# A change to a kernel

A Trainium2 kernel in Tile. Each change is traced through the code before it is run; then its result is given, and at the end why.

## The inputs

The reference program's inputs, by name, type and shape:

~~~text
L0_attn_x: float32 [8, 512, 128]
L0_attn_w_qkv: float32 [384, 128]
L0_attn_w_out: float32 [128, 128]
L0_ffn_ln1_g: float32 [128]
L0_ffn_ln1_b: float32 [128]
L0_ffn_ln2_g: float32 [128]
L0_ffn_ln2_b: float32 [128]
L0_ffn_w_qkv: float32 [128, 384]
L0_ffn_w_o: float32 [128, 128]
L0_ffn_w_gate: float32 [128, 8]
L0_ffn_w1: float32 [8, 128, 512]
L0_ffn_b1: float32 [8, 512]
L0_ffn_w2: float32 [8, 512, 128]
L0_ffn_b2: float32 [8, 128]
~~~

## The kernel

This version passes the check below. Parts that the changes do not touch are left out, as marked.

~~~python
from collections import deque
from contextlib import ExitStack
import concourse.bass as bass
import concourse.tile as tile
from concourse import mybir
from concourse.masks import make_identity
from concourse._compat import with_exitstack
F32 = mybir.dt.float32
I32 = mybir.dt.int32
BF16 = mybir.dt.bfloat16
AF = mybir.ActivationFunctionType
ALU = mybir.AluOpType
AX = mybir.AxisListType
PSUM = bass.MemoryType.PSUM
P = 128
B, S, D = 8, 512, 128
NT = S // P
H, HD = 16, 8
R = 4
HP = 32
E, F = 8, 512
NF = F // P
EPS = 1e-5
NEG = -1e30
SCALE = HD ** -0.5
PHASES = ((0, 7), (7, 8))
RS = B * S + P
ROW = D + 2
NOWHERE = 1 << 20
IN_ORDER = {getattr(mybir.EngineType, e) for e in ("PE", "Activation", "DVE", "Pool")}
AHEAD = 8
LAT = {"PE": 0.21, "ACT": 0.08, "DVE": 0.08, "POOL": 0.08, "SP": 2.5}
OVER = {"ACT": 0.11, "DVE": 0.085, "POOL": 0.05, "SP": 0.0}
TURN = 0.11
SWITCH = {"rf": 0.2, "fr": 0.14, "ff": 0.09}
AHEAD_OF = 5.2
PAIR, ONE = "pair", "one"
AHEAD_MOST = 60.0
LAG_B = 3.8
C_LATE = 3.6
C_FIRST = -2.7
CLOSE = True
LENT = 13
DRAIN, DRAIN_LATE = 0.32, 0.1
RUN = 4.6
class Res:
    def __init__(self, items):
        self.items = list(items)
        self.free = [(0.0, i) for i in range(len(self.items))]
        self.lent = None
    def lend(self, item):
        self.lent = len(self.items)
        self.items.append(item)
        self.free.append((0.0, self.lent))
    def choice(self, op):
        return sorted(f for f in self.free if not (op.late and f[1] == self.lent))
class Banks:
    def __init__(self, tile, n):
        self.tile, self.at = tile, [0.0] * n
    def start(self, t, pairs, ones):
        for s in sorted({t} | {a for a in self.at if a is not None and a > t}):
            if self.choose(s, pairs, ones) is not None:
                return s
        return None
    def choose(self, t, pairs, ones):
        free = [a is not None and a <= t for a in self.at]
        got = []
        for _ in range(pairs):
            i = next((i for i in range(0, len(free), 2) if free[i] and free[i + 1]), None)
            if i is None:
                return None
            free[i] = free[i + 1] = False
            got.append((i, 2))
        for _ in range(ones):
            can = [i for i in range(len(free)) if free[i]]
            if not can:
                return None
            i = min(can, key=lambda i: (free[i ^ 1], i))
            free[i] = False
            got.append((i, 1))
        return got
class Op:
    def __init__(self, eng, dur, fn, deps, due, acq, rel, lane):
        self.eng, self.dur, self.fn, self.due, self.lane = eng, dur, fn, due, lane
        self.acq, self.rel = acq, rel
        self.outs, self.wait, self.ready, self.cont, self.done, self.shape, self.late = [], 0, 0.0, False, False, None, False
        for d in deps:
            if d is not None:
                self.wait += 1
                d.outs.append(self)
class Schedule:
    def __init__(self, banks):
        self.ops, self.held, self.banks = [], {}, banks
    def add(self, eng, dur, fn, deps=(), due=0.0, acq=(), rel=(), lane=None):
        op = Op(eng, dur, fn, deps, due, acq, rel, lane)
        self.ops.append(op)
        return op
    def starts(self, op):
# ... lines 99 to 104 left out
        for res, _ in op.acq:
# ... lines 106 to 112 left out
    def run(self):
# ... lines 114 to 116 left out
        todo = {e: [] for e in LAT}
        left = len(self.ops)
        self.rows = sorted((o for o in self.ops if o.lane is not None), key=lambda o: o.due)
        for op in self.ops:
            if op.wait == 0:
                todo[op.eng].append(op)
        while left:
            best = None
# ... lines 125 to 136 left out
            for o in todo["PE"]:
# ... lines 138 to 142 left out
                if o.lane is None:
                    full.append((max(s, max(lane) + (
                        SWITCH["rf"] if mode == "row" else SWITCH["ff"] * (shape != o.shape))), o))
                else:
                    rows.append((max(s, lane[o.lane] + (SWITCH["fr"] if mode == "full" else 0.0)), o))
            pick = None
            if rows:
# ... lines 150 to 184 left out
            if banks:
                pairs = sum(res is PAIR for res, _ in o.acq)
                for key, (i, n) in zip(banks, self.banks.choose(t, pairs, len(banks) - pairs)):
                    self.held[key] = (n, i)
                    self.banks.at[i : i + n] = [None for _ in range(n)]
# ... lines 190 to 198 left out
            if o.eng == "PE":
# ... lines 200 to 203 left out
                else:
                    if mode == "full":
                        lane = [lane[0] + SWITCH["fr"], lane[1] + SWITCH["fr"]]
                    lane[o.lane] = o.end
                    mode = "row"
# ... lines 209 to 211 left out
            for key in o.rel:
# ... lines 213 to 215 left out
                else:
                    res.free.append((o.end + LAT[o.eng], i))
            for d in o.outs:
                d.wait -= 1
                same = d.eng == o.eng and o.eng in ("DVE", "ACT", "POOL") or (
                    o.eng == "PE" and d.eng == "PE" and o.lane == d.lane)
                d.ready = max(d.ready, o.end + (0.035 * (o.eng != "PE") if same else LAT[o.eng]))
                if d.wait == 0:
                    todo[d.eng].append(d)
            self.span = o.end
    def __getitem__(self, key):
        res, i = self.held[key]
        if isinstance(res, int):
            return self.banks.tile[:, i : i + res] if res > 1 else self.banks.tile[:, i]
        return res.items[i]
# ... lines 231 to 249 left out
):
    nc = tc.nc
    cp = ctx.enter_context(tc.tile_pool(name="const", bufs=1))
    keep = ctx.enter_context(tc.tile_pool(name="keep", bufs=1))
    ps = ctx.enter_context(tc.tile_pool(name="ps", bufs=1, space=PSUM))
    dram = ctx.enter_context(tc.tile_pool(name="dram", bufs=1, space=bass.MemoryType.DRAM))
    psum = ps.tile([P, 8, 512], F32, name="psum")
    w1_sb = keep.tile([P, E * F], F32, name="w1_sb")
# ... lines 258 to 262 left out
    warm = cp.tile([P, 1], F32, name="warm")
    nc.vector.memset(warm, 0.0)
    nc.scalar.activation(warm, warm, AF.Exp)
    ident = cp.tile([P, P], F32, name="ident")
    make_identity(nc, ident)
    masks = cp.tile([P, 2, 4, P], BF16, name="masks")
    eye = cp.tile([P, 4, HP], BF16, name="eye")
    with tc.tile_pool(name="mload", bufs=1) as ml:
        mask_f = ml.tile([P, 2, 4, P], F32, name="mask_f")
        eye_f = ml.tile([P, 4, HP], F32, name="eye_f")
# ... lines 273 to 292 left out
    GT, LT = 0, 1
    kmask = cp.tile([P, 4], F32, name="kmask")
# ... lines 295 to 297 left out
    augp = cp.tile([P, 4], F32, name="augp")
# ... lines 299 to 301 left out
    aug = cp.tile([P, 4], F32, name="aug")
    nc.vector.tensor_scalar(aug, augp, -1.0, None, ALU.mult)
    def aug_of(v):
        return (v + 2) % 4
    rev = cp.tile([P, NT, E], F32, name="rev")
    ebase = cp.tile([P, NT, E], F32, name="ebase")
# ... lines 308 to 310 left out
    nhalf = cp.tile([P, NT], F32, name="nhalf")
    nc.gpsimd.memset(nhalf, -0.5)
    ones = cp.tile([P, P], F32, name="ones")
    nc.gpsimd.memset(ones, 1.0)
    before = cp.tile([P, P], F32, name="before")
# ... lines 316 to 319 left out
    NBMAX = max((b1_ - b0_) * 2 * NT + E - 1 for b0_, b1_ in PHASES)
    iot = cp.tile([P, NBMAX], I32, name="iot")
    nc.gpsimd.iota(iot, pattern=[[1, NBMAX]], base=0, channel_multiplier=0)
    blockno = cp.tile([P, NBMAX], F32, name="blockno")
    nc.vector.tensor_copy(blockno, iot)
    iop = cp.tile([P, 1], I32, name="iop")
    nc.gpsimd.iota(iop, pattern=[[0, 1]], base=0, channel_multiplier=1)
    part = cp.tile([P, 1], F32, name="part")
    nc.vector.tensor_copy(part, iop)
    upto = cp.tile([P, E, E], F32, name="upto")
# ... lines 330 to 334 left out
    blank = cp.tile([P, ROW], F32, name="blank")
# ... lines 336 to 339 left out
    rows = cp.tile([4, P], F32, name="rows")
# ... lines 341 to 344 left out
    lnp = cp.tile([P, 4], F32, name="lnp")
    nc.vector.tensor_copy(lnp, pr[:, 0:4])
    b1_sb = cp.tile([E, F], F32, name="b1_sb")
    nc.scalar.dma_start(b1_sb, b1)
    wg_sb = cp.tile([P, E], F32, name="wg_sb")
    nc.scalar.dma_start(wg_sb, w_gate)
    w_in = [cp.tile([P, 3, D], F32, name=f"w_in{L}") for L in range(2)]
    wo = [cp.tile([P, D], F32, name=f"wo{L}") for L in range(2)]
# ... lines 353 to 358 left out
    w2_sb = keep.tile([P, E * NF * D], F32, name="w2_sb")
    xsum_d = dram.tile([B, S, D], F32, name="xsum_d")
    xs_d, ys_d = [], []
    for i, (b0_, b1_) in enumerate(PHASES):
        xs_d.append(dram.tile([E * RS + P, ROW], F32, name=f"xs{i}"))
        ys_d.append(dram.tile([(b1_ - b0_) * S * 2, D], F32, name=f"ys{i}"))
# ... lines 365 to 367 left out
    def scatter(kind, i, dst, index, src, rows):
        inst = nc.gpsimd.indirect_dma_start(
            dst, bass.IndirectOffsetOnAxis(ap=index, axis=0), src, None,
            bounds_check=rows - 1, oob_is_err=False,
        ).ins
        done = (scattered if kind == "xs" else returned)[i]
        tc.declare_no_dep(inst, group=f"{kind}{i}", reason="distinct rows")
        tc.add_to_no_dep_group(f"{kind}{i}", inst)
        done.append(inst)
    def after_all(inst, done):
        for d in done:
            tc.add_manual_dep(
                inst.ins, d.name,
                mybir.DependencyInfo(mybir.DependencyClass.Sync, mybir.DependencyReason.DATA),
                reason="reads rows that any of them wrote",
            )
    with tc.tile_pool(name="att", bufs=2) as ap, tc.tile_pool(
        name="moe", bufs=2
    ) as mp, tc.manual_schedule(engines=IN_ORDER):
        vbuf = []
        for i in range(2):
            t = ap.tile([P, NT, R, 4, HP], F32, name=f"vbuf{i}", bufs=1)
# ... lines 390 to 395 left out
        for vp in range(2):
            t = ap.tile([P, NT, P], F32, name=f"mxbuf{vp}", bufs=1)
            nc.gpsimd.memset(t, 0.0)
            mxbuf.append(t)
            t = ap.tile([P, 22, 2 * R], F32, name=f"mabuf{vp}", bufs=1)
# ... lines 401 to 403 left out
        add = sch.add
        BIG, SMALL = PAIR, ONE
        PT = [
            Res([ap.tile([P, R, 512], F32, name=f"p{i}_{n}", bufs=1) for n in range(k)])
# ... lines 408 to 411 left out
        def tags(n):
            return Res([None] * n)
        XIN, X1, XH, ACTT, QC, KV = tags(4), tags(4), tags(2), tags(2), tags(3), tags(3)
        VB, OSB, QM, OH, RT, XS, ROWT = (
            tags(2), tags(2), tags(2), tags(3), tags(1), tags(1), tags(2)
        )
        MX, MA = [tags(1) for _ in range(2)], [tags(1) for _ in range(2)]
        xin, x1, actT, osb, qc, kv, vb = {}, {}, {}, {}, {}, {}, {}
        got = {}
# ... lines 421 to 425 left out
        DUR = (30.0, 40.0)
        begin, t = [], 0.0
        for L, _ in sets:
            begin.append(t)
            t += DUR[L]
        END = t
        def transposes(bank, src):
            for t in range(NT):
                nc.tensor.transpose(bank[:, t * P : (t + 1) * P], src[t], ident)
        def norm(key, src, dst, after, due, gap, acq=(), rel=()):
            st = {}
            def stats():
                st["st"] = ap.tile([P, NT, 6], F32, tag="st", name=f"st_{key}", bufs=2)
                for t in range(NT):
                    nc.vector.bn_stats(st["st"][:, t, :], src()[:, t, :])
            def aggr():
                st["mv"] = ap.tile([P, NT, 2], F32, tag="mv", name=f"mv_{key}", bufs=2)
                st["rstd"] = ap.tile([P, NT], F32, tag="rstd", name=f"rstd_{key}", bufs=2)
                for t in range(NT):
                    nc.vector.bn_aggr(st["mv"][:, t, :], st["st"][:, t, :])
                nc.vector.tensor_scalar(st["rstd"], st["mv"][:, :, 1], EPS, None, ALU.add)
            def power():
                nc.gpsimd.tensor_tensor(st["rstd"], st["rstd"], nhalf, ALU.pow)
            def apply(t):
                nc.gpsimd.tensor_scalar(
                    dst(t), src()[:, t, :], st["mv"][:, t, 0:1], st["rstd"][:, t : t + 1],
                    ALU.subtract, ALU.mult,
                )
# ... lines 454 to 462 left out
        def load_x(b):
            def f():
                if b == 0:
                    xin[b] = x0
                    return
                xin[b] = ap.tile([P, NT, D], F32, tag="xin", name=f"xin{b}", bufs=4)
                nc.sync.dma_start(xin[b], x[b].rearrange("(t p) d -> p t d", p=P))
            got["xin", b] = add(
                "SP", 0.1, f, due=b * DUR[0] - 20, acq=[(XIN, ("xin", b))] if b else ()
            )
        def pre(n, L, b):
# ... lines 474 to 477 left out
            else:
                def dst(t):
                    if t == 0:
                        xh[0] = ap.tile([P, NT, D], F32, tag="xh", name=f"xh{b}")
                    return xh[0][:, t, :]
# ... lines 483 to 485 left out
            def turn():
                transposes(sch["pt", n], [src()[:, t, :] for t in range(NT)])
            def evict():
                a = actT[L, b] = ap.tile([P, S], F32, tag="actT", name=f"actT{L}_{b}")
                if L == 0:
                    nc.scalar.copy(a, sch["pt", n])
                else:
                    nc.scalar.activation(
                        a, sch["pt", n], AF.Identity, bias=lnp[:, 1:2], scale=lnp[:, 0:1]
                    )
# ... lines 496 to 498 left out
            def mul(key, c):
                nc.tensor.matmul(sch[key, n], w_in[L][:, c, :], actT[L, b], start=True, stop=True)
            def q_out():
                qc[L, b] = ap.tile([P, S], F32, tag="qc", name=f"qc{L}_{b}", bufs=3)
                nc.scalar.copy(qc[L, b], sch["pq", n])
            def k_out(v):
                if v == 0:
                    kv[L, b] = ap.tile([P, 4, S], F32, tag="kv", name=f"kv{L}_{b}", bufs=3)
                w = aug_of(v)
                nc.scalar.activation(
                    kv[L, b][:, v, :], sch["pk", n], AF.Identity, bias=aug[:, w : w + 1],
                    scale=kmask[:, v : v + 1],
                )
# ... lines 512 to 521 left out
            def val():
                for t in range(NT):
                    nc.tensor.matmul(
                        sch["pv", n][:, t * P : (t + 1) * P], actT[L, b][:, t * P : (t + 1) * P],
                        w_in[L][:, 2, :], start=True, stop=True,
                    )
            def val_out(w):
                if w == 0:
                    vb[n] = sch["vb", n]
                vd = vb[n].rearrange("p t r v c -> p (t r) v c")
                vs = sch["pv", n].rearrange("p (u i w d) -> p u i w d", i=2, w=2, d=HD)
                nc.vector.tensor_copy(vd[:, :, w::2, HD * w : HD * (w + 1)], vs[:, :, :, w, :])
# ... lines 534 to 538 left out
        def a_tiles(L):
            own = [[(q, q * P, q * P, P, vv) for q in range(NT)] for vv in range(2)]
            if L == 0:
                prev = [[(q, (q - 1) * P, (q - 1) * P, P, vv) for q in range(1, NT)]
                        for vv in range(2)]
                return [t for vv in range(2) for t in (
                    ("own", vv, own[vv], GT, NT), ("prev", vv, prev[vv], LT, 3))]
            far = [[(3, 0, 0, 3 * P, vv), (1, 3 * P, 0, P, vv)] for vv in range(2)]
            return [t for vv in range(2) for t in (
                ("own", vv, own[vv], GT, NT), ("far", vv, far[vv], None, 4))] + [
                ("two", None, [(2, 0, 0, 2 * P, 0), (2, 2 * P, 0, 2 * P, 1)], None, 4)]
        def b_tiles(L):
            if L == 0:
                return [t for vv in range(2) for t in (
                    (0, [(0, 0, 0, 2 * P, vv), (1, 2 * P, P, 2 * P, vv)],
                     [(True, [0], 2 * P), (False, [P], 2 * P)]),
                    (1, [(2, 0, 2 * P, 2 * P, vv), (3, 2 * P, 3 * P, P, vv)],
                     [(True, [0, 2 * P], 0), (False, [P], 0)]))]
            return [t for vv in range(2) for t in (
                (0, [(0, 0, 0, 4 * P, vv)], [(True, [0], 0)]),
                (1, [(1, 0, P, 3 * P, vv), (3, 3 * P, 3 * P, P, vv)], [(True, [0, 3 * P], 0)]))] + [
                (2, [(2, 0, 2 * P, 2 * P, 0), (2, 2 * P, 2 * P, 2 * P, 1)], [(True, [0], 2 * P)])]
# ... lines 561 to 599 left out
            def top():
                t = sch[key]
                m = mabuf[vp].rearrange("p n (r c) -> p r n c", c=2)[:, 2 * pr : 2 * pr + 2]
                if what == "two":
                    m, u = m[:, :, 20], t.rearrange("p j (n k) -> p j n k", k=2 * P)
                else:
                    u = t.rearrange("p j (n k) -> p j n k", k=P)[:, :, 0:nb, :]
                    m = m[:, :, {"own": slice(0, 4), "prev": slice(19, 22),
                                 "far": slice(7, 20, 4)}[what], vv]
                nc.vector.tensor_reduce(out=m, in_=u, axis=AX.X, op=ALU.max)
            return add("DVE", {4: 1.23, 3: 0.96}[nb], top, [o], due - 3, rel=[key])
        def p_key(n, vp, m_):
            return ("p", n, vp, m_)
# ... lines 613 to 617 left out
            def go(m):
                blk, c0, o0, pw_, pv = parts[m]
                for j in range(2):
                    r = 2 * pr + j
                    g = slice(HP * r, HP * (r + 1))
                    nc.tensor.matmul(
                        sch[keys[j]][:, c0 : c0 + pw_],
                        kv[L, b][g, 2 * vp + pv, blk * P : (blk + 1) * P],
                        qm[n, vp][g, o0 : o0 + pw_], start=(m == 0), stop=(m == len(parts) - 1),
                    )
# ... lines 628 to 637 left out
            def ex(j):
                nc.scalar.activation(
                    sch[pk_][:, 2 * pr + j, 0:w], sch[keys[j]][:, 0:w], AF.Exp, scale=SCALE
                )
# ... lines 642 to 649 left out
        def select(n, L, vp, m_, deps, due):
# ... lines 651 to 657 left out
                    def f(c0=c0, s=s, dist=dist):
                        pt = sch[pk_]
                        if dist:
                            o_ = pt.rearrange("p r (n k) -> p (r n) k", k=dist)[:, :, c0 : c0 + P]
                        else:
                            o_ = pt[:, :, c0 : c0 + P]
                        nc.gpsimd.affine_select(
                            out=o_, in_=o_, compare_op=ALU.is_ge, fill=0.0, base=0,
                            pattern=[[0, o_.shape[1]], [s, P]], channel_multiplier=-s,
                        )
                    o = add("POOL", 1.1 if dist else 0.64, f, deps if o is None else [o], due)
            return o
        def values_of(n, L, b, vp, m_, due, deps, last):
            tiles = b_tiles(L)
            parts = tiles[m_][1]
            pk_, key = p_key(n, vp, m_), ("po", n, vp)
            o = None
            for m, (kb, c0, q0, w, vv) in enumerate(parts):
                first = m_ == 0 and m == 0
                end = m_ == len(tiles) - 1 and m == len(parts) - 1
                def f(kb=kb, c0=c0, q0=q0, w=w, vv=vv, first=first, end=end):
                    split = L == 0 and vv == 0 and kb > 0 and w > P
                    for o_ in (0, P) if split else (0,):
                        k = P if split else w
                        for r in range(R):
                            nc.tensor.matmul(
                                sch[key][HP * r : HP * (r + 1), q0 + o_ : q0 + o_ + k],
                                vb[n][:, kb, r, 2 * vp + vv, :],
                                sch[pk_][:, r, c0 + o_ : c0 + o_ + k], start=first, stop=end,
                            )
# ... lines 688 to 694 left out
        def pair(n, L, b, vp):
# ... lines 696 to 703 left out
            def mx_view():
                m = mxbuf[vp].rearrange("p q (r c e) -> p q r c e", r=R, c=4)
                return m[:, :, :, a // 8 : a // 8 + 2, 0]
            def top(q):
                m = mabuf[vp].rearrange("p n (r c) -> p r c n", c=2)
                if L == 1 and q == 3:
                    src = m[:, :, :, 3:16:4]
                else:
                    src = m[:, :, :, q : q + 19 : 18]
                nc.vector.tensor_reduce(out=mx_view()[:, q], in_=src, axis=AX.X, op=ALU.max)
# ... lines 714 to 719 left out
            def turn():
                transposes(sch["pm", n, vp], [mxbuf[vp][:, q, :] for q in range(NT)])
            def put():
                qm[n, vp] = ap.tile([P, S], F32, tag="qm", name=f"qm{n}_{vp}")
                nc.vector.tensor_tensor(qm[n, vp], sch["pm", n, vp], qc[L, b], ALU.add)
# ... lines 725 to 742 left out
            def o_out():
                oh[0] = ap.tile([P, S], F32, tag="oh", name=f"oh{n}_{vp}", bufs=3)
                nc.scalar.copy(oh[0], sch["po", n, vp])
            o = add("ACT", 0.59, o_out, [last], t3, acq=[(OH, ("oh", n, vp))],
                    rel=[("po", n, vp)] + ([("vb", n)] if vp == 1 else []))
            def turn_o():
                transposes(sch["tr", n, vp], [oh[0][:, q * P : (q + 1) * P] for q in range(NT)])
            def recip():
                if vp == 0:
                    osb[L, b] = ap.tile([P, NT, D], F32, tag="osb", name=f"osb{L}_{b}")
                u = sch["tr", n, vp].rearrange("p (u c) -> p u c", c=HP)
                rs[0] = ap.tile([P, NT * R, 2, 1], F32, tag="rs", name=f"rs{n}_{vp}")
                nc.vector.reciprocal(rs[0][:, :, :, 0], u[:, :, 16:18])
            def scaled():
                u = sch["tr", n, vp].rearrange("p (u c) -> p u c", c=HP)
                o_ = osb[L, b].rearrange("p q (r v d) -> p (q r) v d", r=R, v=4)
                nc.vector.tensor_tensor(
                    o_[:, :, 2 * vp : 2 * vp + 2, :],
                    u[:, :, 0:16].rearrange("p u (v d) -> p u v d", v=2),
                    rs[0].to_broadcast([P, NT * R, 2, HD]), ALU.mult,
                )
# ... lines 764 to 772 left out
        def project(n, L, b, resid, due, rel):
            oT, r = {}, {}
            def turn():
                transposes(sch["pj", n], [osb[L, b][:, t, :] for t in range(NT)])
            def evict():
                oT[0] = ap.tile([P, S], F32, tag="oh", name=f"oT{n}", bufs=3)
                nc.scalar.copy(oT[0], sch["pj", n])
            def mul():
                for t in range(NT):
                    nc.tensor.matmul(
                        sch["py", n][:, t * P : (t + 1) * P], oT[0][:, t * P : (t + 1) * P], wo[L],
                        start=True, stop=True,
                    )
            def plus():
                r[0] = ap.tile([P, NT, D], F32, tag="r", name=f"r{n}", bufs=1)
                nc.vector.tensor_tensor(
                    r[0].rearrange("p t d -> p (t d)"), sch["py", n],
                    resid().rearrange("p t d -> p (t d)"), ALU.add,
                )
# ... lines 792 to 798 left out
        def post0(n, b, due):
            o, r = project(n, 0, b, lambda: xin[b], due, [("xin", b)] if b else [])
            def dst(t):
                if t == 0:
                    x1[b] = ap.tile([P, NT, D], F32, tag="x1", name=f"x1_{b}", bufs=4)
                return x1[b][:, t, :]
            got["x1", b] = norm(f"o{b}", lambda: r[0], dst, [o], due + 5, 1.5,
                                acq=[(X1, ("x1", b))], rel=[("r", n)])
        run_of, row = {}, {}
        def post1(n, b, due):
            o, r = project(n, 1, b, lambda: x1[b], due, [])
            xsum = {}
            def total():
                xsum[0] = ap.tile([P, NT, D], F32, tag="xsum", name=f"xsum{b}", bufs=1)
                nc.gpsimd.tensor_tensor(xsum[0], x1[b], r[0], ALU.add)
            def store():
                nc.sync.dma_start(xsum_d[b].rearrange("(t p) d -> p t d", p=P), xsum[0])
            s = add("POOL", 1.27, total, [o], due + 8, acq=[(XS, ("xs", b))], rel=[("x1", b)])
            s = got["stored", b] = add("SP", 0.1, store, [s], due + 9, rel=[("xs", b)])
            def dst(t):
                if t == 0:
                    row[b] = ap.tile([P, 2, NT, ROW], F32, tag="row", name=f"row{b}")
                return row[b][:, 0, t, 0:D]
# ... lines 822 to 824 left out
            def turn():
                transposes(sch["pt1", n], [row[b][:, 0, t, 0:D] for t in range(NT)])
            def evict():
                xT[0] = ap.tile([P, S], F32, tag="actT", name=f"xfT{b}")
                nc.scalar.activation(
                    xT[0], sch["pt1", n], AF.Identity, bias=lnp[:, 3:4], scale=lnp[:, 2:3]
                )
# ... lines 832 to 839 left out
        def gating(n, b, xT, after, copied, due):
            ph = phase_of[b]
            T = {}
            def g(nm, *w):
                T[nm] = ap.tile([P, *w], F32, tag=nm, name=f"{nm}{b}", bufs=1)
                return T[nm]
            def bc(t):
                return t.to_broadcast([P, NT, E])
            def logits():
                for t in range(NT):
                    nc.tensor.matmul(
                        sch["pl", n][:, t * E : (t + 1) * E], xT[0][:, t * P : (t + 1) * P], wg_sb,
                        start=True, stop=True,
                    )
            ch = []
            def on(dur, f):
                ch.append((dur, f))
            def run(after, due, gap, acq=(), rel=()):
                o = after
                for i, (dur, f) in enumerate(ch):
                    o = add("DVE", dur, f, o if isinstance(o, list) else [o], due + gap * i,
                            rel=rel if i == 0 else ())
                ch.clear()
                return o
            V = nc.vector
            def ex():
                nc.scalar.activation(g("pr", NT, E), T["lg"], AF.Exp)
            def dest():
                for k in range(2):
                    nc.gpsimd.iota(
                        row[b][:, k, :, D].bitcast(I32), pattern=[[2 * P, NT]],
                        base=2 * S * (b - PHASES[ph][0]) + k, channel_multiplier=2,
                    )
            def places():
                pp = sch["pp", n]
                nc.tensor.matmul(
                    pp[:, 0 : NT * E], before, T["both"].rearrange("p t e -> p (t e)"), start=True,
                    stop=False,
                )
                nc.tensor.matmul(
                    pp[:, 0 : NT * E], ones, run_of[ph][:, 0:NT].rearrange("p t e -> p (t e)"),
                    start=False, stop=True,
                )
# ... lines 883 to 919 left out
            def seen0():
                seen = T["seen"] = ap.tile([P, NT + 1, E], F32, tag="seen", name=f"seen{b}")
                if b == PHASES[ph][0]:
                    V.memset(seen[:, 0], 0.0)
                else:
                    V.tensor_copy(seen[:, 0], run_of[ph][:, NT])
                run_of[ph] = seen
# ... lines 927 to 942 left out
            for k in range(2):
                on(0.2, lambda k=k: V.tensor_tensor(
                    T["hits"][:, k], T["hits"][:, k], T["at"][:, 0], ALU.mult))
            on(0.22, lambda: V.tensor_reduce(
                out=g("posf", 2, NT).rearrange("p k t -> p (k t)"),
                in_=T["hits"].rearrange("p k t e -> p (k t) e"), axis=AX.X, op=ALU.add))
            def pos():
                T["pos"] = ap.tile([P, 2, NT], I32, tag="pos", name=f"pos{b}")
                V.tensor_copy(T["pos"], T["posf"])
            on(0.2, pos)
            o = got["gated"] = run([o, m], due + 14, 0.5, rel=[("pp", n)])
            for i in range(2 * NT):
                t, k = divmod(i, 2)
                o = add("POOL", 1.28, lambda t=t, k=k: scatter(
                    "xs", ph, xs_d[ph], T["pos"][:, k, t : t + 1], row[b][:, k, t, :], E * RS + P
                ), [o], due + 17 + i)
            done = add("SP", 2.0, lambda: None, [o], due + 20, rel=[("row", b)])
            got["sent", b] = o
            if b == PHASES[ph][1] - 1:
                table(n, ph, o, due + 17)
        tables = {}
        def table(n, ph, after, due):
            NB, M = (PHASES[ph][1] - PHASES[ph][0]) * 2 * NT + E - 1, (
                PHASES[ph][1] - PHASES[ph][0]) * NT
            T = {}
            def g(nm, *w, dt=F32, kept=False):
                T[nm] = mp.tile(
                    [P, *w], dt, tag=f"{nm}{ph}" if kept else nm, name=f"{nm}_{ph}", bufs=1
                )
                return T[nm]
            def counts():
                nc.tensor.matmul(
                    sch["pcnt", ph][:, 0:E], ones, run_of[ph][:, NT], start=True, stop=True
                )
            def tails():
                cnt = g("cnt", E, 1)
                nc.vector.tensor_copy(cnt[:, :, 0], sch["pcnt", ph][:, 0:E])
                tail, taili = g("tail", E), g("taili", E, dt=I32)
                nc.vector.scalar_tensor_tensor(
                    tail, cnt[:, :, 0], part[:, 0:1], ebase[:, 0], ALU.add, ALU.add
                )
                nc.vector.tensor_copy(taili, tail)
            def split():
                cnt, more, nb = T["cnt"], g("more", E, M), g("nb", 1, E)
                nc.vector.scalar_tensor_tensor(
                    more, blockno[:, 0:M].rearrange("p (o m) -> p o m", o=1).to_broadcast([P, E, M]),
                    float(P), cnt.to_broadcast([P, E, M]), ALU.mult, ALU.is_lt,
                )
                nc.vector.tensor_reduce(out=nb[:, 0], in_=more, axis=AX.X, op=ALU.add)
                acc, ends = g("acc", E, E), g("ends", 1, E)
                nc.vector.tensor_tensor(acc, upto, nb.to_broadcast([P, E, E]), ALU.mult)
                nc.vector.tensor_reduce(out=ends[:, 0], in_=acc, axis=AX.X, op=ALU.add)
            def owner():
                nb, ends = T["nb"], T["ends"]
                ind, indn = g("ind", NB, E), g("indn", NB, E)
                nc.vector.tensor_tensor(
                    ind, ends.to_broadcast([P, NB, E]),
                    blockno[:, 0:NB].rearrange("p (j o) -> p j o", o=1).to_broadcast([P, NB, E]),
                    ALU.is_le,
                )
                nc.vector.tensor_tensor(indn, ind, nb.to_broadcast([P, NB, E]), ALU.mult)
                ej, sj = g("ej", NB), g("sj", NB)
                nc.vector.tensor_reduce(out=ej, in_=ind, axis=AX.X, op=ALU.add)
                nc.vector.tensor_reduce(out=sj, in_=indn, axis=AX.X, op=ALU.add)
            def addresses():
                ej, sj, rj = T["ej"], T["sj"], g("rj", NB)
                nc.vector.tensor_tensor(sj, blockno[:, 0:NB], sj, ALU.subtract)
                nc.vector.tensor_scalar(rj, ej, float(RS), None, ALU.mult)
                nc.vector.scalar_tensor_tensor(rj, sj, float(P), rj, ALU.mult, ALU.add)
                rji = g("rji", NB, dt=I32, kept=True)
                nc.vector.tensor_scalar(rj, rj, float(E * RS), None, ALU.min)
                nc.vector.tensor_copy(rji, rj)
                nc.vector.tensor_scalar(ej, ej, float(E - 1), None, ALU.min)
                eji = g("eji", NB, dt=I32, kept=True)
                nc.vector.tensor_scalar(sj, ej, float(F), None, ALU.mult)
                nc.vector.tensor_copy(eji, sj)
                bji = g("bji", NB, dt=I32, kept=True)
                nc.vector.tensor_scalar(sj, ej, float(D), None, ALU.mult)
                nc.vector.tensor_copy(bji, sj)
                nc.vector.tensor_scalar(
                    g("oh", NB), ej, part[:, 0:1], None, ALU.is_equal
                )
            def biases():
                for c in range(NF):
                    nc.tensor.matmul(
                        sch["pb", ph][:, c * NB : (c + 1) * NB], b1_sb[:, c * P : (c + 1) * P],
                        T["oh"][0:E], start=True, stop=True,
                    )
            def bias_out():
                bias = g("bias", NF, NB, kept=True)
                nc.scalar.copy(bias.rearrange("p c j -> p (c j)"), sch["pb", ph][:, 0 : NF * NB])
                tables[ph] = T["rji"], T["eji"], T["bji"], bias
            o = add("PE", 0.2, counts, [got["gated"]], due, acq=[(SMALL, ("pcnt", ph))])
            o = add("DVE", 0.5, tails, [o], due + 1, rel=[("pcnt", ph)])
            s = after
            for e in range(E):
                s = add("POOL", 1.28, lambda e=e: scatter(
                    "xs", ph, xs_d[ph], T["taili"][:, e : e + 1], blank, E * RS + P
                ), [o, s], due + 9 + e)
            got["filled", ph] = s
            o = add("DVE", 1.2, split, [o], due + 2)
            o = add("DVE", 1.6, owner, [o], due + 3)
            o = add("DVE", 2.0, addresses, [o], due + 4)
            o = add("PE", 0.7, biases, [o], due + 5, acq=[(SMALL, ("pb", ph))])
            got["table", ph] = add("ACT", 0.4, bias_out, [o], due + 6, rel=[("pb", ph)])
        PEng, DVng, SPng = (
            mybir.EngineType.PE, mybir.EngineType.DVE, mybir.EngineType.SP
        )
        XB, MXT, MY, GB = tags(AHEAD + 4), tags(3), tags(3), tags(3)
        WC = Res([w1_sb[:, i * F : (i + 1) * F] for i in range(E)])
        xb, xT, eo, gb, hT = {}, {}, {}, {}, {}
        def block(k, ph, j, due):
            tag = ("e", k)
            def load():
                rji = tables[ph][0]
                r = nc.values_load(
                    rji[0:1, j : j + 1], engines=(SPng,), min_val=0, max_val=E * RS,
                    skip_runtime_bounds_check_because="the table is clipped",
                )
                xb[k] = mp.tile([P, ROW], F32, tag="xb", name=f"xb{k}", bufs=AHEAD + 4)
                after_all(nc.sync.dma_start(xb[k], xs_d[ph][bass.ds(r, P)]), scattered[ph])
            def turn_x():
                eo[k] = nc.values_load(
                    tables[ph][1][0:1, j : j + 1], engines=(PEng,), min_val=0, max_val=(E - 1) * F,
                    skip_runtime_bounds_check_because="the table is clipped",
                )
                nc.tensor.transpose(sch["mx", k][:, 0:P], xb[k][:, 0:D], ident)
            def x_out():
                xT[k] = mp.tile([P, P], F32, tag="mxT", name=f"mxT{k}", bufs=3)
                nc.vector.tensor_scalar(
                    xT[k], sch["mx", k][:, 0:P], lnp[:, 2:3], lnp[:, 3:4], ALU.mult, ALU.add
                )
            def fetch():
                r = nc.values_load(
                    tables[ph][2][0:1, j : j + 1], engines=(SPng,), min_val=0, max_val=(E - 1) * D,
                    skip_runtime_bounds_check_because="the table is clipped",
                )
                nc.sync.dma_start(sch["wc", k], w1.rearrange("e d f -> (e d) f")[bass.ds(r, D)])
            def second():
                r = nc.values_load(
                    tables[ph][2][0:1, j : j + 1], engines=(DVng,), min_val=0, max_val=(E - 1) * D,
                    skip_runtime_bounds_check_because="the table is clipped",
                )
                gb[k] = mp.tile([P, D], F32, tag="gb", name=f"gb{k}", bufs=3)
                nc.vector.tensor_scalar(
                    gb[k], got["b2"][:, bass.ds(r, D)], xb[k][:, D + 1 : D + 2], None, ALU.mult
                )
            def up():
                x_, w_ = xT.pop(k), sch["wc", k]
                for c in range(NF):
                    nc.tensor.matmul(
                        sch["mh", k][:, c * P : (c + 1) * P], w_[:, c * P : (c + 1) * P], x_,
                        start=True, stop=True,
                    )
            def gelu(c):
                if c == 0:
                    hT[k] = ap.tile([P, F], F32, tag="qc", name=f"hT{k}", bufs=3)
                nc.scalar.activation(
                    hT[k][:, c * P : (c + 1) * P], sch["mh", k][:, c * P : (c + 1) * P],
                    AF.Gelu_apprx_tanh, bias=tables[ph][3][:, c, j : j + 1], scale=1.0,
                )
            def down():
                h, py = hT.pop(k), sch["my", k]
                for c in range(NF):
                    nc.tensor.matmul(
                        py[:, 0:D], h[:, c * P : (c + 1) * P], w2_sb[:, bass.ds(eo[k] + c * D, D)],
                        start=(c == 0), stop=(c == NF - 1),
                    )
            def y_out():
                got["y", k] = mp.tile([P, D], F32, tag="my", name=f"my{k}", bufs=3)
                nc.vector.scalar_tensor_tensor(
                    got["y", k], sch["my", k][:, 0:D], xb[k][:, D + 1 : D + 2], gb.pop(k), ALU.mult,
                    ALU.add,
                )
            def back():
                n = (PHASES[ph][1] - PHASES[ph][0]) * S * 2
                scatter("ys", ph, ys_d[ph], xb.pop(k)[:, D : D + 1].bitcast(I32), got["y", k], n)
            x_ = add("SP", 0.3, load, [got["table", ph], got["filled", ph]],
                     due - 14, acq=[(XB, ("xb", k))])
            o = add("PE", 0.2, turn_x, [x_, got.get(("turned", k - 1))], due - 5,
                    acq=[(SMALL, ("mx", k)), (MXT, ("mxT", k))])
            got["turned", k] = o
            o = add("DVE", 0.35, x_out, [o], due - 4, rel=[("mx", k)])
            w_ = add("SP", 0.3, fetch, [got["table", ph], got["weights"]], due - 14,
                     acq=[(WC, ("wc", k))])
            g_ = add("DVE", 0.75, second, [x_, got["weights"]], due - 3, acq=[(GB, ("gb", k))])
            o = add("PE", 0.86, up, [o, w_], due, acq=[(SMALL, ("mh", k)), (QC, ("hT", k))],
                    rel=[("mxT", k), ("wc", k)])
            us = [
                add("ACT", 0.37, lambda c=c: gelu(c), [o], due + 3 + 0.01 * c,
                    rel=[("mh", k)] if c == NF - 1 else ())
                for c in range(NF)
            ]
            for u in us:
                u.shape = "gelu"
            o = add("PE", 0.86, down, us, due + 3.5, acq=[(SMALL, ("my", k)), (MY, ("yt", k))], rel=[("hT", k)])
            o = add("DVE", 0.35, y_out, [o, g_], due + 4, rel=[("my", k), ("gb", k)])
            o = add("POOL", 1.28, back, [o], due + 6)
            d = add("SP", 0.0, lambda: None, [o], due + 6, rel=[("yt", k), ("xb", k)])
            got["back", k] = o
        def finish(b, after, due):
            ph = phase_of[b]
            r0 = (b - PHASES[ph][0]) * S * 2
            T = {}
            def first():
                T["r"] = ap.tile([P, NT, D], F32, tag="xin", name=f"fr{b}", bufs=4)
                nc.sync.dma_start(T["r"], xsum_d[b].rearrange("(t p) d -> p t d", p=P))
            def rows_(h):
                T[h] = ap.tile([P, 2, 2, D], F32, tag="oh", name=f"yl{b}_{h}", bufs=3)
                after_all(nc.sync.dma_start(
                    T[h], ys_d[ph][r0 + h * S : r0 + (h + 1) * S].rearrange(
                        "(t p k) d -> p t k d", p=P, k=2
                    )
                ), returned[ph])
            def plus(h, k):
                rh = T["r"][:, 2 * h : 2 * h + 2]
                (nc.gpsimd, nc.vector)[k].tensor_tensor(rh, rh, T[h][:, :, k, :], ALU.add)
            def stats():
                T["st"] = ap.tile([P, NT, 6], F32, tag="st", name=f"st_f{b}", bufs=2)
                for t in range(NT):
                    nc.vector.bn_stats(T["st"][:, t, :], T["r"][:, t, :])
            def aggr():
                T["mv"] = ap.tile([P, NT, 2], F32, tag="mv", name=f"mv_f{b}", bufs=2)
                T["rstd"] = ap.tile([P, NT], F32, tag="rstd", name=f"rstd_f{b}", bufs=2)
                for t in range(NT):
                    nc.vector.bn_aggr(T["mv"][:, t, :], T["st"][:, t, :])
                nc.vector.tensor_scalar(T["rstd"], T["mv"][:, :, 1], EPS, None, ALU.add)
            def power():
                nc.gpsimd.tensor_tensor(T["rstd"], T["rstd"], nhalf, ALU.pow)
            def apply(t):
                r = T["r"]
                nc.vector.tensor_scalar(
                    r[:, t, :], r[:, t, :], T["mv"][:, t, 0:1], T["rstd"][:, t : t + 1],
                    ALU.subtract, ALU.mult,
                )
            def store():
                nc.sync.dma_start(out[b].rearrange("(t p) d -> p t d", p=P), T["r"])
            f = add("SP", 0.1, first, [got["stored", b]], due, acq=[(XIN, ("fr", b))])
            ps_ = []
            for h in range(2):
                o = add("SP", 0.1, lambda h=h: rows_(h), [after, f], due, acq=[(OH, ("yl", b, h))])
                o = add("POOL", 0.8, lambda h=h: plus(h, 0), [o, f], due + 4)
                ps_.append(add("DVE", 0.42, lambda h=h: plus(h, 1), [o], due + 5,
                               rel=[("yl", b, h)]))
            o = add("DVE", 0.86, stats, ps_, due + 6)
            o = add("DVE", 0.6, aggr, [o], due + 7)
            o = add("POOL", 1.05, power, [o], due + 8)
            for t in range(NT):
                o = add("DVE", 0.27, lambda t=t: apply(t), [o], due + 9)
            add("SP", 0.1, store, [o], due + 10, rel=[("fr", b)])
        def late_weights():
            nc.tensor.transpose(sch["pw2", 0][:, 0:P], w0[:, 3, :], ident)
        def wo_out():
            nc.vector.tensor_copy(wo[0], sch["pw2", 0][:, 0:P])
        def second_bias():
            t = ap.tile([P, 4, S], F32, tag="kv", name="b2_sb", bufs=3)
            got["b2"] = t.rearrange("p v s -> p (v s)")[:, 0 : E * D]
            nc.sync.dma_start(
                got["b2"], b2.rearrange("(o e) d -> o (e d)", o=1).to_broadcast([P, E * D])
            )
        def experts_weights():
            nc.sync.dma_start(
                w2_sb.rearrange("p (e c d) -> p e c d", e=E, c=NF),
                w2.rearrange("e (c p) d -> p e c d", p=P),
            )
            for d in xs_d:
                nc.scalar.dma_start(d[E * RS : E * RS + P], blank)
        VB.items = vbuf
        o = add("PE", TURN, late_weights, (), 8.0, acq=[(SMALL, ("pw2", 0))])
        got["wo"] = add("DVE", 0.3, wo_out, [o], 9.0, rel=[("pw2", 0)])
        for b in range(B):
            load_x(b)
        for n, (L, b) in enumerate(sets):
            pre(n, L, b)
            for vp in range(2):
                due = pair(n, L, b, vp)
            (post0, post1)[L](n, b, due)
        lent.append(got["stage"])
        o = add("SP", 0.1, experts_weights, lent, END - 60.0)
        o = add("SP", 1.0, second_bias, [o], END - 50.0, acq=[(KV, "b2")])
        got["weights"] = add("SP", 8.0, lambda: None, [o], END - 60.0)
        k, due = 0, END + 14.0
        for ph, (b0, b1_) in enumerate(PHASES):
            N = (b1_ - b0) * 2 * NT + E - 1
            for j in range(N):
                block(k, ph, j, due)
                k, due = k + 1, due + 2.0
            for i, b in enumerate(range(b0, b1_)):
                finish(b, got["back", k - 1], due + (8 + 5 * i if ph == 0 else 8))
        sch.run()
_INS = [
    'L0_attn_x', 'L0_attn_w_qkv', 'L0_attn_w_out', 'L0_ffn_ln1_g', 'L0_ffn_ln1_b',
    'L0_ffn_ln2_g', 'L0_ffn_ln2_b', 'L0_ffn_w_qkv', 'L0_ffn_w_o', 'L0_ffn_w_gate',
    'L0_ffn_w1', 'L0_ffn_b1', 'L0_ffn_w2', 'L0_ffn_b2',
]
_OUTS = [((8, 512, 128), 'float32')]
def kernel(**inputs):
    import numpy as _np
    import concourse.bacc as _bacc
    import concourse.tile as _tile
    from concourse import mybir as _mybir
    from concourse.bass_utils import run_bass_kernel_spmd as _run
    nc = _bacc.Bacc("TRN2", target_bir_lowering=False, num_devices=1)
    arrays, args = {}, []
    for name in _INS:
        a = _np.ascontiguousarray(inputs[name])
        arrays[f"in_{name}_dram"] = a
        args.append(nc.dram_tensor(f"in_{name}_dram", a.shape, _mybir.dt.from_np(a.dtype), kind="ExternalInput").ap())
    for i, (shape, dtype) in enumerate(_OUTS):
        dt = _mybir.dt.from_np(_np.dtype(dtype))
        args.append(nc.dram_tensor(f"out_{i}_dram", shape, dt, kind="ExternalOutput").ap())
    with _tile.TileContext(nc) as tc:
        attn_moe_kernel(tc, *args)
    r = _run(nc, [arrays], core_ids=[0])
    got = tuple(r.results[0][f"out_{i}_dram"] for i in range(len(_OUTS)))
    return got[0]
~~~

## The check

Each version is built for the chip and then run in the instruction-level simulator with its race detector on. The run must end, and the outputs must be finite and agree with the reference within bounds. A version can fail by a data race, a semaphore race, a deadlock, NaN or inf, wrong values, a read of memory that it has not written, or a refusal by the build. The simulator fills memory that was never written with NaN and refuses most reads of bytes that still belong to an earlier tile. Tile gives a tile its slot at its first write; tiles of one tag take their slots in the order in which the code first writes them, while other ready work may be reordered; a deadlock over slots is found when the kernel is built. The race detector takes semaphore waits and drains, with what follows from them, as order. Queue order serves between TensorE's matmuls and transposes, except in the row-tile case below; on another engine it does not order a compute instruction's write after an earlier compute instruction's read, whatever the distance. It also counts as data races, when nothing orders them, two engines on one PSUM bank and 32-partition quadrant, reads included; two matmuls from different row tiles of one tiling mode into one bank and quadrant; and two Pool instructions in which different Q7 cores both read or both write the same 16 partitions, the cores being counted from each operand's start partition. A wait on an engine's compute instruction covers its earlier compute instructions. Most reads of SBUF or PSUM bytes last written under another tensor's name are refused, padding included.

## Change 1, to the kernel above

~~~diff
--- before.py
+++ after.py
@@ -23,7 +23,7 @@
 EPS = 1e-5
 NEG = -1e30
 SCALE = HD ** -0.5
-PHASES = ((0, 7), (7, 8))
+PHASES = ((0, 6), (6, 8))
 RS = B * S + P
 ROW = D + 2
 NOWHERE = 1 << 20
@@ -1140,60 +1140,68 @@
             o = add("POOL", 1.28, back, [o], due + 6)
             d = add("SP", 0.0, lambda: None, [o], due + 6, rel=[("yt", k), ("xb", k)])
             got["back", k] = o
-        def finish(b, after, due):
+        def finish(b, h, after, due, room):
             ph = phase_of[b]
-            r0 = (b - PHASES[ph][0]) * S * 2
-            T = {}
+            r0 = (b - PHASES[ph][0]) * S * 2 + h * S
+            T, HT_ = {}, NT // 2
             def first():
-                T["r"] = ap.tile([P, NT, D], F32, tag="xin", name=f"fr{b}", bufs=4)
-                nc.sync.dma_start(T["r"], xsum_d[b].rearrange("(t p) d -> p t d", p=P))
-            def rows_(h):
-                T[h] = ap.tile([P, 2, 2, D], F32, tag="oh", name=f"yl{b}_{h}", bufs=3)
+                T["r"] = ap.tile([P, HT_, D], F32, tag="xin", name=f"fr{b}_{h}", bufs=4)
+                nc.sync.dma_start(
+                    T["r"], xsum_d[b, h * S // 2 : (h + 1) * S // 2].rearrange("(t p) d -> p t d", p=P)
+                )
+            def rows_():
+                T["y"] = room() if room else ap.tile(
+                    [P, HT_, 2, D], F32, tag="oh", name=f"yl{b}_{h}", bufs=3
+                )
                 after_all(nc.sync.dma_start(
-                    T[h], ys_d[ph][r0 + h * S : r0 + (h + 1) * S].rearrange(
-                        "(t p k) d -> p t k d", p=P, k=2
-                    )
+                    T["y"], ys_d[ph][r0 : r0 + S].rearrange("(t p k) d -> p t k d", p=P, k=2)
                 ), returned[ph])
-            def plus(h, k):
-                rh = T["r"][:, 2 * h : 2 * h + 2]
-                (nc.gpsimd, nc.vector)[k].tensor_tensor(rh, rh, T[h][:, :, k, :], ALU.add)
+            def plus(k):
+                (nc.gpsimd, nc.vector)[k].tensor_tensor(T["r"], T["r"], T["y"][:, :, k, :], ALU.add)
             def stats():
-                T["st"] = ap.tile([P, NT, 6], F32, tag="st", name=f"st_f{b}", bufs=2)
-                for t in range(NT):
+                T["st"] = ap.tile([P, HT_, 6], F32, tag="st", name=f"st_f{b}_{h}", bufs=2)
+                T["mv"] = ap.tile([P, HT_, 2], F32, tag="mv", name=f"mv_f{b}_{h}", bufs=2)
+                T["rstd"] = ap.tile([P, HT_], F32, tag="rstd", name=f"rstd_f{b}_{h}", bufs=2)
+                T["nm"] = ap.tile([P, HT_], F32, tag="nm", name=f"nm{b}_{h}", bufs=2)
+                for t in range(HT_):
                     nc.vector.bn_stats(T["st"][:, t, :], T["r"][:, t, :])
-            def aggr():
-                T["mv"] = ap.tile([P, NT, 2], F32, tag="mv", name=f"mv_f{b}", bufs=2)
-                T["rstd"] = ap.tile([P, NT], F32, tag="rstd", name=f"rstd_f{b}", bufs=2)
-                for t in range(NT):
+                for t in range(HT_):
                     nc.vector.bn_aggr(T["mv"][:, t, :], T["st"][:, t, :])
                 nc.vector.tensor_scalar(T["rstd"], T["mv"][:, :, 1], EPS, None, ALU.add)
             def power():
-                nc.gpsimd.tensor_tensor(T["rstd"], T["rstd"], nhalf, ALU.pow)
+                nc.gpsimd.tensor_tensor(T["rstd"], T["rstd"], nhalf[:, 0:HT_], ALU.pow)
+            def shift():
+                nc.vector.scalar_tensor_tensor(
+                    T["nm"], T["mv"][:, :, 0], -1.0, T["rstd"], ALU.mult, ALU.mult
+                )
             def apply(t):
                 r = T["r"]
-                nc.vector.tensor_scalar(
-                    r[:, t, :], r[:, t, :], T["mv"][:, t, 0:1], T["rstd"][:, t : t + 1],
-                    ALU.subtract, ALU.mult,
+                nc.scalar.activation(
+                    r[:, t, :], r[:, t, :], AF.Identity, bias=T["nm"][:, t : t + 1],
+                    scale=T["rstd"][:, t : t + 1],
                 )
             def store():
-                nc.sync.dma_start(out[b].rearrange("(t p) d -> p t d", p=P), T["r"])
-            f = add("SP", 0.1, first, [got["stored", b]], due, acq=[(XIN, ("fr", b))])
-            ps_ = []
-            for h in range(2):
-                o = add("SP", 0.1, lambda h=h: rows_(h), [after, f], due, acq=[(OH, ("yl", b, h))])
-                o = add("POOL", 0.8, lambda h=h: plus(h, 0), [o, f], due + 4)
-                ps_.append(add("DVE", 0.42, lambda h=h: plus(h, 1), [o], due + 5,
-                               rel=[("yl", b, h)]))
-            o = add("DVE", 0.86, stats, ps_, due + 6)
-            o = add("DVE", 0.6, aggr, [o], due + 7)
-            o = add("POOL", 1.05, power, [o], due + 8)
-            for t in range(NT):
-                o = add("DVE", 0.27, lambda t=t: apply(t), [o], due + 9)
-            add("SP", 0.1, store, [o], due + 10, rel=[("fr", b)])
+                nc.sync.dma_start(
+                    out[b, h * S // 2 : (h + 1) * S // 2].rearrange("(t p) d -> p t d", p=P), T["r"]
+                )
+            f = add("SP", 0.4, first, [got["stored", b]], due, acq=[(XIN, ("fr", b, h))])
+            o = add("SP", 0.4, rows_, [after, f], due,
+                    acq=() if room else [(OH, ("yl", b, h))])
+            o = add("POOL", 0.5, lambda: plus(0), [o, f], due + 4)
+            o = add("DVE", 0.28, lambda: plus(1), [o], due + 5,
+                    rel=() if room else [("yl", b, h)])
+            o = add("DVE", 0.85, stats, [o], due + 6)
+            o = add("POOL", 1.05, power, [o], due + 7)
+            o = add("DVE", 0.15, shift, [o], due + 8)
+            o = [add("ACT", 0.3, lambda t=t: apply(t), [o], due + 8 + 0.01 * t) for t in range(HT_)]
+            add("SP", 0.4, store, o, due + 9, rel=[("fr", b, h)])
         def late_weights():
             nc.tensor.transpose(sch["pw2", 0][:, 0:P], w0[:, 3, :], ident)
         def wo_out():
             nc.vector.tensor_copy(wo[0], sch["pw2", 0][:, 0:P])
+        rooms = []
+        def last_rows():
+            rooms.append(ap.tile([P, 4, S], F32, tag="kv", name="rooms", bufs=3))
         def second_bias():
             t = ap.tile([P, 4, S], F32, tag="kv", name="b2_sb", bufs=3)
             got["b2"] = t.rearrange("p v s -> p (v s)")[:, 0 : E * D]
@@ -1227,8 +1235,17 @@
             for j in range(N):
                 block(k, ph, j, due)
                 k, due = k + 1, due + 2.0
-            for i, b in enumerate(range(b0, b1_)):
-                finish(b, got["back", k - 1], due + (8 + 5 * i if ph == 0 else 8))
+            last = ph == len(PHASES) - 1
+            if last:
+                got["room"] = add("SP", 0.0, last_rows, [got["back", k - 1]], due,
+                                  acq=[(KV, "last")])
+            for i in range(2 * (b1_ - b0)):
+                finish(
+                    b0 + i // 2, i % 2, got["room" if last else ("back", k - 1)],
+                    due + 8 + (0.0 if last else 2.5 * i),
+                    (lambda i=i: rooms[0][:, i].rearrange("p (t k d) -> p t k d", k=2, d=D))
+                    if last else None,
+                )
         sch.run()
 _INS = [
     'L0_attn_x', 'L0_attn_w_qkv', 'L0_attn_w_out', 'L0_ffn_ln1_g', 'L0_ffn_ln1_b',
~~~

### Trace

1. The hunks, in order.
   - `PHASES` becomes ((0,6),(6,8)). This touches `NBMAX`, the sizes of `xs_d` and `ys_d`, the table tiles, and the scatter bases.
   - `finish` becomes one call per half of a batch. It uses tags "xin", "oh", "st", "mv", "rstd" and a new "nm" (bufs=2). `room` may supply the tile for the `ys` rows. The statistics become one DVE op, `shift` is new, and `apply` moves to ACT.
   - `rooms` and `last_rows` are new: one tile [P,4,S] under tag "kv".
   - The driver makes 2*(b1_-b0) calls of `finish`. For the last phase all have `due + 8` and read into `rooms`.

2. Phase sizes. NB is 6*8+7 = 55 for phase 0 and 2*8+7 = 23 for phase 1, so `NBMAX` is 55, where it was 63. The bias matmuls fill 4*55 = 220 columns and later 92, inside one 512-column bank. M is 48 and 16. `ys_d` has 6144 and 2048 rows. `dest` uses base `2 * S * (b - PHASES[ph][0])`, which for b=7 is 1024, with top index 2047. `seen0` restarts the count at b=6, and `table` is called at b=5 and b=7. The worst count per expert stays below RS. These indices close.

3. Could the half-batch addressing be wrong? For b=7, h=1, r0 = 1*1024+512 = 1536, and the slice 1536:2048 with k=2, p=128 gives t=2, shape [128,2,2,128]. The tile is [P,2,2,D]. `xsum_d[b, 256:512]` gives [128,2,128]. Token h*256 + t*128 + p has rows at twice that plus k, so the halves match. `out` uses the same slice, and all four halves of batches 6 and 7 are covered by i=0..3.

4. Could `rooms` be read before it is filled, or overlap live bytes? `rooms[0][:, i]` is [P,512], viewed as [P,2,2,128], and each i is a separate row. `rows_` writes it whole by DMA before `plus` reads it. `last_rows` runs before every `rows_` of that phase, because each depends on `got["room"]`. "kv" has three slots: `b2_sb` holds one, the attention tiles are finished, and `rooms` takes another. The KV resource also has room. `after_all` still adds a dependency on every `returned` scatter. Closed.

5. Operands. `nm` = mean * -1 * rstd, and ACT computes scale*x + bias = (x - mean)*rstd, which is right. The operands are [P,1] in SBUF. The form func(scale*in + bias) is what the Trainium skill gives in "ScalarE: Activation LUTs". `nhalf[:, 0:2]` matches `rstd` [P,2]. `nm` is written by `shift` before `apply`. Space grows by two small padded slots, while the table tiles shrink for phase 0 and grow slightly for phase 1. No limit is evidently approached.

6. Resources of the schedule. "xin" has four places in both `XIN` and the tag, released by `store`. "oh" is released after `plus(1)`. The tags "st", "mv", "rstd" and "nm" have two slots and no `Res` in the schedule. Nothing printed stops `run` from ordering a third `stats` before the first tile's last reader. The question is whether that order arises.

7. What would that order mean? `stats` of half 2 first writes "mv" and "rstd" tiles that need slots held by halves 0 and 1. The mv tile of half 0 is last read by `shift` of half 0, on DVE. The rstd tile of half 0 is last read by `apply` on ACT, itself behind `shift`. DVE is in `IN_ORDER`, so if `stats`(2) precedes `shift`(0) on DVE, the slot waits for an instruction behind the waiter. That is a cycle.

8. Phase 0 first. Half i has `stats` at base+6+2.5i and `shift` at base+8+2.5i. `stats`(i+2) is at base+11+2.5i, later than `shift`(i). Due times favour the safe order there, though readiness in the left-out `run` lines also counts.

9. Last phase. All four halves have equal due times: `plus(0)` +4, `plus(1)` +5, `stats` +6, `power` +7, `shift` +8. All `rows_` wait on the same `room` op and cost 0.4 each, so arrivals are 0, 0.4, 0.8, 1.2.
   - POOL `plus(0)` at 0.5 each ends at 0.5, 1.0, 1.5, 2.0.
   - DVE: `plus(1)` of half 0 runs 0.58-0.86, and `stats`(0) runs 0.90-1.75. The other three `plus(1)` end near 2.03, 2.31, 2.59. `stats`(1) ends at 3.44.
   - POOL: `power`(0) is ready at 1.83, starts at 2.0 when `plus(0)` of half 3 ends, and ends at 3.05. `shift`(0) is ready at 3.13.
   - DVE free at 3.44: both `stats`(2), ready since about 2.3 and due +6, and `shift`(0), ready at 3.13 and due +8, are candidates.

10. The exact key in `run` is left out. Smaller due gives `stats`(2), and longer readiness also gives `stats`(2). Counting `OVER` (0.085 on DVE, 0.05 on POOL) leaves the same choice. A key preferring the chain nearest its end would save it, but no printed line shows one.

11. Does the earlier version meet this? Its last phase held one batch, hence one set of statistics, and its phase 0 batches were 5 apart in due. Four equal-due sets on two slots is new here. With `stats`(2) placed first, DVE stops at its `mv` write: mv(0) awaits `shift`(0) behind it, and rstd(0) awaits `apply`(0), which awaits `shift`(0). Nothing else frees a slot.

12. Remaining places. `apply` on ACT writes different columns of `T["r"]`, and `store` depends on both ops. Pool operands start at partition 0, so core ranges agree. PSUM is untouched by the changed code.

13. Weighing. Indices, values, legality and the `rooms` tile hold. The one fault is slot order in the last phase: "mv" and "rstd" with bufs=2, four halves at one due, and DVE in order. It rests on the left-out selection rule, but both plausible keys give the cycle. The forecast is a deadlock over slots, found at build.

Verdict before the run: it deadlocks (chance of passing: 30 in 100).

### Result

The version deadlocked.

~~~text
DeadlockException: Deadlock detected!
Tile mv_f7_0_12588 (needed by I-12593, InstBNStatsAggregate from kernel.py::1169) is waiting for a slot of tag 'mv' of pool 'att' (bufs=2); all of that tag's slots are held by mv_f6_0_12564, mv_f6_1_12579.
If the tiles on a line above must be live at the same time, raise bufs= for their tag or give some of them another tag.
  line 1271, in kernel: with _tile.TileContext(nc) as tc:
~~~

## Trying a fix

Steps 7 and 9 to 11 found this fault: mv_f7_0_12588 is half 2, asking at its InstBNStatsAggregate for an "mv" slot that mv_f6_0_12564 and mv_f6_1_12579 hold under bufs=2. The repair needs slots for four open halves, in "rstd" and "nm" too.

~~~diff
--- before.py
+++ after.py
@@ -1161,7 +1161,7 @@
             def stats():
                 T["st"] = ap.tile([P, HT_, 6], F32, tag="st", name=f"st_f{b}_{h}", bufs=2)
-                T["mv"] = ap.tile([P, HT_, 2], F32, tag="mv", name=f"mv_f{b}_{h}", bufs=2)
-                T["rstd"] = ap.tile([P, HT_], F32, tag="rstd", name=f"rstd_f{b}_{h}", bufs=2)
-                T["nm"] = ap.tile([P, HT_], F32, tag="nm", name=f"nm{b}_{h}", bufs=2)
+                T["mv"] = ap.tile([P, HT_, 2], F32, tag="fmv", name=f"mv_f{b}_{h}", bufs=4)
+                T["rstd"] = ap.tile([P, HT_], F32, tag="frstd", name=f"rstd_f{b}_{h}", bufs=4)
+                T["nm"] = ap.tile([P, HT_], F32, tag="nm", name=f"nm{b}_{h}", bufs=4)
                 for t in range(HT_):
                     nc.vector.bn_stats(T["st"][:, t, :], T["r"][:, t, :])
~~~

`XIN` has four places, held from `first` to `store`, so at most four halves are open and each finds its own slot. "st" may stay at two, since its last reader is in the same `stats` op. Ten more 32-byte slots cost 320 bytes per partition, less than the smaller phase 0 table tiles give back. The remaining risk is a second fault that the deadlock hid, perhaps in `rooms` or the left-out lines; a pass is likely. Chance of passing: 84 in 100.

The patched version passed the check.

The run confirms that four slots each for the `mv`, `rstd` and `nm` tiles of `finish`, the first two under the new tags "fmv" and "frstd", cure the deadlock, with the half-batch `finish` and its equal dues kept; the patched version was not run on a chip. It adds no order. The three raises and the two new tags ran together, so the run does not show that each is needed. By step 11 the raise for "rstd" is, since rstd(0) is held behind the same `shift`(0); the one for "nm" stays open. The bound of four comes from `XIN`; a fifth place there would end it, and the halves that can be open would have to be counted again.

## Why change 1 failed

The rule comes from the message and the code: on an in-order engine a first write cannot wait for a slot that is freed only by, or after, a later instruction of that engine. `run` counts only what an op names in `acq`, and no op of `finish` names these tags there. Before the change the last phase had one batch, hence one set of statistics, and the batches of phase 0 stood 5 apart in due.

On a chip. The build stops while the instructions are being ordered, so no program exists and nothing reaches a chip.

The trace in hindsight. Step 7 stated the cycle, and steps 9 and 10 found the order that produces it: the third `stats` ahead of the first `shift`. The message bears both out: it gives the "mv" write as the place where DVE stops, and by the code the last reader of mv_f6_0 is `shift`.

Step 2 is false in "M is 48 and 16": `(PHASES[ph][1] - PHASES[ph][0]) * NT` gives 6*4 = 24 and 2*4 = 8. Nothing later used it. Step 1 is false in that `PHASES` touches the size of `xs_d`: each tile is `[E * RS + P, ROW]`, and `RS` is `B * S + P`. Nothing rested on that either.

Steps 9 and 10 rested on the selection rule in `run`, which is left out, so the order of the two DVE ops was a guess. The result settles that doubt for the last phase. Step 8's doubt about phase 0 was no failure in the patched version, which has four slots; with two slots the message points the same way for "mv", since both slots had passed to halves of batch 6 when the build stopped. The pass shows no second fault behind the deadlock.

To carry over. When a change splits a stage into more pieces that can be open together under a manual in-order schedule, as equal due times allow, take each tag without a scheduled resource. Count how many pieces can come to their first write on an engine before the first piece's last reader there, or before an instruction of that engine which a last reader elsewhere awaits, and compare with `bufs`.
